# Seven-product multiplication extended to the fourth sweep, with the pinned diagonal blocks given up to make room for its operand sums

A Trainium2 kernel in raw Bass, reviewed for correctness before it was run.

## The reference

~~~python
import numpy as np
import jax
import jax.numpy as jnp
def _softmax(x, axis=-1):
    return jax.nn.softmax(x, axis=axis)
def _gelu(x):
    return jax.nn.gelu(x, approximate=True)
def _silu(x):
    return jax.nn.silu(x)
def _sigmoid(x):
    return jax.nn.sigmoid(x)
def _layernorm(x, axis=-1, eps=1e-05):
    m = jnp.mean(x, axis=axis, keepdims=True)
    v = jnp.var(x, axis=axis, keepdims=True)
    return (x - m) / jnp.sqrt(v + eps)
def _scatter_add(tgt, idx, src, axis=0):
    return tgt.at[idx].add(src)
def _segment_sum(src, seg, n):
    return jax.ops.segment_sum(src, seg, n)
kernel_name = 'mk_adj_preln_d4_adj_r2_058dcc'
def setup_inputs(seed: int=0):
    np.random.seed(seed)
    _w = jnp.asarray
    def _rec_inputs():
        import jax
        import jax.numpy as jnp
        _gk = jax.random.key(seed)
        x = -0.000929 + 1 * jax.random.normal(jax.random.fold_in(_gk, 1), (8192, 64), jnp.float32)
        _a = jax.random.bernoulli(jax.random.fold_in(_gk, 2), 0.00195312, (8192, 8192))
        _a = jnp.logical_or(_a, jnp.eye(8192, dtype=bool))
        _af = _a.astype(jnp.float32)
        _af = _af * jax.random.uniform(jax.random.fold_in(_gk, 3), (8192, 8192), jnp.float32, 0.05, 1)
        adj = _af
        return (x, adj)
    x, adj = _rec_inputs()
    def _L0_gnn_setup():
        import jax, jax.numpy as jnp
        import numpy as np
        HOP = 2
        N = 8192
        HIDDEN = 64
        key = jax.random.key(seed)
        k1, k2, k3 = jax.random.split(key, 3)
        user_embs = jax.random.normal(k1, (N, HIDDEN), dtype=jnp.float32)
        adj = jax.random.uniform(k2, (N, N), dtype=jnp.float32)
        limit = float(np.sqrt(6.0 / (2 * HIDDEN + HIDDEN)))
        W = jax.random.uniform(k3, (HOP, 2 * HIDDEN, HIDDEN), dtype=jnp.float32, minval=-limit, maxval=limit)
        return {'user_embs': user_embs, 'adj': adj, 'W': W}
    _L0_gnn_all = _L0_gnn_setup()
    _L0_gnn_in = {k: v for k, v in _L0_gnn_all.items() if k in ('W',)}
    del _L0_gnn_all
    def _L1_gnn_setup():
        import jax, jax.numpy as jnp
        import numpy as np
        N = 8192
        IN_F = 64
        OUT_F = 64
        key = jax.random.key(seed)
        k_x, k_adj, k_w = jax.random.split(key, 3)
        x = jax.random.normal(k_x, (N, IN_F), dtype=jnp.float32)
        adj = jax.random.uniform(k_adj, (N, N), dtype=jnp.float32)
        std = float(np.sqrt(2.0 / (IN_F + OUT_F)))
        weight = jax.random.normal(k_w, (IN_F, OUT_F), dtype=jnp.float32) * std
        bias = jnp.zeros((OUT_F,), dtype=jnp.float32)
        return {'x': x, 'adj': adj, 'weight': weight, 'bias': bias}
    _L1_gnn_all = _L1_gnn_setup()
    _L1_gnn_in = {k: v for k, v in _L1_gnn_all.items() if k in ('weight', 'bias')}
    del _L1_gnn_all
    def _L2_gnn_setup():
        import jax, jax.numpy as jnp
        import numpy as np
        P_DROP = 0.1
        key = jax.random.key(seed)
        k1, k2, k3 = jax.random.split(key, 3)
        N, D = (8192, 64)
        x = jax.random.normal(k1, (N, D), dtype=jnp.float32)
        adj = jax.random.uniform(k2, (N, N), dtype=jnp.float32)
        u = jax.random.uniform(k3, (N, D), dtype=jnp.float32)
        return {'x': x, 'adj': adj, 'u': u}
    _L2_gnn_all = _L2_gnn_setup()
    _L2_gnn_in = {k: v for k, v in _L2_gnn_all.items() if k in ('u',)}
    del _L2_gnn_all
    def _L3_gnn_setup():
        import jax, jax.numpy as jnp
        import numpy as np
        N = 8192
        F = 64
        O = 64
        key = jax.random.key(seed)
        k1, k2, k3 = jax.random.split(key, 3)
        features = jax.random.normal(k1, (N, F), dtype=jnp.float32)
        adj = jax.random.uniform(k2, (N, N), dtype=jnp.float32)
        W = jax.random.normal(k3, (O, 2 * F), dtype=jnp.float32)
        return {'features': features, 'adj': adj, 'W': W}
    _L3_gnn_all = _L3_gnn_setup()
    _L3_gnn_in = {k: v for k, v in _L3_gnn_all.items() if k in ('W',)}
    del _L3_gnn_all
    return {'x': x, 'adj': adj, 'L0_gnn_W': _L0_gnn_in['W'], 'L1_gnn_weight': _L1_gnn_in['weight'], 'L1_gnn_bias': _L1_gnn_in['bias'], 'L2_gnn_u': _L2_gnn_in['u'], 'L3_gnn_W': _L3_gnn_in['W']}
def reference(x, adj, L0_gnn_W, L1_gnn_weight, L1_gnn_bias, L2_gnn_u, L3_gnn_W):
    import jax
    import jax.numpy as jnp
    def _L0_gnn_ref(user_embs, adj, W):
        import jax, jax.numpy as jnp
        import numpy as np
        HOP = 2
        N = 8192
        HIDDEN = 64
        x = user_embs
        for k in range(HOP):
            agg = adj @ x
            x = jnp.tanh(jnp.concatenate([agg, x], axis=1) @ W[k])
        return x
    def _L1_gnn_ref(x, adj, weight, bias):
        import jax, jax.numpy as jnp
        import numpy as np
        N = 8192
        IN_F = 64
        OUT_F = 64
        support = jnp.matmul(x, weight)
        output = jnp.matmul(adj, support)
        return output + bias
    def _L2_gnn_ref(x, adj, u):
        import jax, jax.numpy as jnp
        import numpy as np
        P_DROP = 0.1
        keep = (u >= P_DROP).astype(x.dtype)
        x_drop = x * keep / (1.0 - P_DROP)
        return jnp.matmul(adj, x_drop)
    def _L3_gnn_ref(features, adj, W):
        import jax, jax.numpy as jnp
        import numpy as np
        N = 8192
        F = 64
        O = 64
        deg = jnp.sum(adj, axis=1, keepdims=True)
        neigh = adj @ features / (deg + 1.0)
        data = jnp.concatenate([features, neigh], axis=-1)
        return data @ W.T
    h = jnp.maximum(_layernorm(x, axis=-1), 0.0)
    x = x + _L0_gnn_ref(h, adj, L0_gnn_W)
    h = jnp.maximum(_layernorm(x, axis=-1), 0.0)
    x = x + _L1_gnn_ref(h, adj, L1_gnn_weight, L1_gnn_bias)
    h = jnp.maximum(_layernorm(x, axis=-1), 0.0)
    x = x + _L2_gnn_ref(h, adj, L2_gnn_u)
    h = jnp.maximum(_layernorm(x, axis=-1), 0.0)
    x = x + _L3_gnn_ref(h, adj, L3_gnn_W)
    return x
_drawn_inputs = setup_inputs
def setup_inputs(seed=0):
    import zlib
    import numpy as np
    out = dict(_drawn_inputs(seed))
    spreads = {'L1_gnn_bias': (0.0, 0.444)}
    factors = {}
    for name, (base, spread) in spreads.items():
        noise = np.random.default_rng([zlib.crc32(name.encode()), seed]).standard_normal(out[name].shape)
        drawn = base * np.exp(spread * noise) if base else spread * noise
        out[name] = jnp.asarray(drawn.astype(out[name].dtype))
    for name, factor in factors.items():
        out[name] = (out[name] * factor).astype(out[name].dtype)
    return out
~~~

## The kernel before

This version passed the check below.

Parts that the change does not touch are left out, as marked.

~~~python
import concourse.bass as bass
from concourse import mybir
from contextlib import ExitStack
N = 8192
F = 64
P = 128
BLOCK = 512
NB = N // BLOCK
TPB = BLOCK // P
SQUARE = 32
QUARTERS = P // SQUARE
SQUARES = BLOCK // SQUARE
HALF = BLOCK // 2
NT = N // P
SWEEPS = 5
GROUP = 4
NGROUPS = NT // GROUP
X_LOADS = ((0, 0, 4), (1, 4, 8), (3, 8, 16))
RING = 8
HELD = 3
KEPT = (14, 15)
FILL_UP = {2: (6, 7, 8, 9, 10, 11, 12, 13), 4: (7, 8, 9, 10, 11, 12, 13)}
FILLS = {2: (1, 1, 3, 1, 1, 1), 4: (3, 1, 2, 1, 0, 0)}
FILL_DOWN = (1, 3, 4, 5, 6, 2, 7, 8, 9)
RETAINED = tuple((NB - 1, j) for j in range(HELD))
FILL_LAST = tuple((NB - 1, j) for j in (1, 2, 3, 4, NB - 1))
DEGREES_LATER = (0,)
DEGREES_AT = 10
DEGREES_BELOW_EARLY = (1, 2)
FILL_HELD = (1, 2)
SHARE = 1.0
TOGETHER = 2
READY_AT = 4
SEVENS = {2: {8: 3, 7: 4, 6: 4, 5: 5, 4: 6, 3: 6, 2: 6, 1: 6}}
SEVENS_FIRST = 3
EPS = 1e-5
P_DROP = 0.1
WITH_OWN_OPERAND = (1, 2, 5)
FIRST_CONSTS = 2
LATER_CONSTS = 6
CONSTS_AT = 3
class Row:
    def __init__(self, r):
        self.r = r
        self.sweep = r // NB + 1
        at = r % NB
        upwards = self.sweep in (2, 4, 5)
        self.i = i = NB - 1 - at if upwards else at
        self.half = (self.sweep - 1) % 2
        self.own = self.sweep in WITH_OWN_OPERAND
        self.single = {1: [*range(i + 1, NB), i], 3: [] if i in FILL_DOWN else [i], 5: [*range(i, -1, -1)]}.get(self.sweep, [])
        self.double = {1: [*range(max(0, i - 2), i)], 2: [*range(NB - 1, i, -1)], 3: [*range(i)], 4: [*range(NB - 1, i, -1)]}\
            .get(self.sweep, [])
        self.sevens = []
        sevens = SEVENS.get(self.sweep, {}).get(i, 0)
        if sevens:
            self.sevens = self.double[:sevens]
            plain = self.double[sevens:]
            order, rest = plain[:SEVENS_FIRST], plain[SEVENS_FIRST:-1]
            for n, j in enumerate(self.sevens):
                order.append(j)
                if n and rest:
                    order.append(rest.pop(0))
            self.double = order + rest + plain[-1:]
ROWS = [Row(r) for r in range(SWEEPS * NB)]
ROW_OF = {(row.sweep, row.i): row for row in ROWS}
class Block:
    def __init__(self, number, row, j, kind, first, last):
        self.number, self.row, self.j, self.kind, self.first, self.last = number, row, j, kind, first, last
        self.seven = kind == "double" and j in row.sevens
def make_plan():
    plan, count = [], [0]
    def extend(steps):
        for step in steps:
            if callable(step):
                step()
            else:
                plan.append(step)
    def blocks(row, js, kind, at=None):
        for n, j in enumerate(js):
            extend((at or {}).get(n, []))
            whole = {"single": row.single, "double": row.double}.get(kind, js)
            plan.append(("block", Block(count[0], row, j, kind, j == whole[0], j == whole[-1])))
            count[0] += 1
        extend((at or {}).get(len(js), []))
    def late(sweep, i, js, taken=True):
        blocks(ROW_OF[sweep, i], js, "late")
        taking = ("added", plan[-1][1])
        if taken:
# ... lines 90 to 94 left out
    def row_of(row, post_at, hoisted=False, between=None):
        n_single = 0 if hoisted else len(row.single)
        total = n_single + len(row.double)
        before = [("post", ROWS[row.r - 1])] if row.r % NB or row.sweep == SWEEPS else []
        if row.double:
            post_at = min(post_at, total - 1)
        at = {n: [] for n in range(total + 1)}
        if n_single == 0:
            at[0].append(("first", row))
        if row.own:
            at[min(1, n_single)].append(("turn", row))
        at[min(post_at, total)] += before
        for n in range(1, total + 1):
            at[n] += between(row.i, n) if between else []
        if row.sweep == 4 and row.i == DEGREES_AT:
            at[min(2, total)].append(("degree", row))
        if n_single:
            at[n_single].insert(0, ("first", row))
        if row.double:
            at[total].append(("doubles", row))
            if n_single:
                blocks(row, row.single, "single", {n: at[n] for n in range(n_single)})
            blocks(row, row.double, "double", {n - n_single: at[n] for n in range(n_single, total + 1)})
        else:
            blocks(row, row.single, "single", at)
    def upwards(sweep, between=None):
        bottom, before = ROW_OF[sweep, NB - 1], ROW_OF[sweep - 1, NB - 1]
        fill = [*FILL_UP[sweep]]
        fills = FILLS[sweep]
        def fill_with(n, taken=True):
            takings = []
            for _ in range(n):
                i = fill.pop()
                takings.append(late(sweep, i, [i], taken))
            return takings
        taking = late(sweep, NB - 2, [NB - 2], False)
        plan.append(("post", before))
        plan.append(taking)
        takings = fill_with(fills[0], False)
        plan.extend(takings[:2])
        late(sweep, NB - 1, [NB - 1])
        if bottom.own:
            plan.append(("turn", bottom))
        plan.append(("first", bottom))
        plan.extend(takings[2:])
        takings = fill_with(fills[1], False)
        if bottom.own:
            plan.extend(takings)
        plan.append(("post", bottom))
        if not bottom.own:
            plan.extend(takings)
        fill_with(fills[2])
        for i in range(NB - 2, -1, -1):
            row = ROW_OF[sweep, i]
            if i >= NB - 4:
                plan.append(("first", row))
                turning = [("turn", row)] if row.own else []
                if i == NB - 2:
                    plan.extend(turning)
                if i < NB - 2 and fills[NB - i]:
                    takings = fill_with(fills[NB - i], False)
                    plan.append(("post", ROWS[row.r - 1]))
                    plan.extend(takings)
                    plan.extend(turning)
                    if i == NB - 3:
                        fill_with(fills[NB - i + 1])
                    blocks(row, row.double, "double")
                else:
                    blocks(row, row.double, "double", {1: [("post", ROWS[row.r - 1])] if i < NB - 2 else []})
                plan.append(("doubles", row))
            else:
                row_of(row, 1, between=between)
    def downwards(row):
        if row.i >= 1 and row.i - 1 not in FILL_UP[row.sweep + 1] and row.i - 1 not in KEPT:
            late(row.sweep + 1, row.i - 1, [row.i - 1])
    for row in ROWS[:NB]:
        groups = [(k, [row.i - 1]) for k in range(row.i + 2, NB)] if row.i else []
        at_first = min(1, len(row.single) - 1)
        begin = 3 if row.i == 1 else 2
        starts = [min(begin + c, len(row.single) - 1) for c in range(len(groups))]
        for n, j in enumerate(row.single):
            plan.append(("block", Block(count[0], row, j, "single", n == 0, n == len(row.single) - 1)))
            count[0] += 1
            if n == (at_first if row.r else NB // 2):
                if row.r:
                    plan.append(("post", ROWS[row.r - 1]))
                plan.append(("turn", row))
            for start, (k, js) in zip(starts, groups):
                if start == n:
                    early(k, js)
        plan.append(("first", row))
        if row.double:
            blocks(row, row.double, "double")
            plan.append(("doubles", row))
        downwards(row)
    upwards(2)
    first, second, third = ROWS[2 * NB: 2 * NB + 3]
    fill = [*FILL_DOWN]
    late(3, fill[0], [fill[0]])
    plan.append(("post", ROWS[2 * NB - 1]))
    takings = [late(3, i, [i], False) for i in fill[1:4]]
    plan.extend(takings[:2])
    blocks(first, first.single, "single")
    plan.append(("first", first))
    plan.extend(takings[2:])
    taking = late(3, fill[4], [fill[4]], False)
    plan.append(("post", first))
    plan.append(taking)
    for i in fill[5:8]:
        late(3, i, [i])
    blocks(second, second.double, "double")
    plan.append(("doubles", second))
    downwards(second)
    plan.append(("post", second))
    blocks(third, third.double[:1], "double")
    late(3, fill[8], [fill[8]])
    blocks(third, third.double[1:], "double")
    plan.append(("doubles", third))
# ... lines 213 to 219 left out
    def of_sweep_5(i, n):
        done = i + 1 if n >= READY_AT else i + 2
        def some():
            due[0] += 1 / SHARE
            ready = {k: [j for j in js if j >= done and (k, j) not in FILL_LAST] for k, js in open_blocks.items()}
            while due[0] >= TOGETHER and any(ready.values()):
                k = max(ready, key=lambda k: (min(len(ready[k]), TOGETHER), max([0, *ready[k]]), k))
                js = ready.pop(k)[:TOGETHER]
                due[0] -= len(js)
                open_blocks[k] = [j for j in open_blocks[k] if j not in js]
                late(SWEEPS, k, js)
        def own():
            if i < DEGREES_AT and n in (3, 5) and unturned and unturned[0].i >= done:
# ... lines 233 to 236 left out
    for row in ROWS[4 * NB:]:
        row.single = open_blocks[row.i]
        steps = []
        if row.i == NB - 1 or row.i == NB - 2 or row.i % 2:
            steps = [("post", of) for of in unposted]
            unposted = []
        unposted.append(row)
        if len(row.single) == 1:
            blocks(row, row.single, "single")
            plan.append(("first", row))
            plan.extend(steps)
        else:
            blocks(row, row.single, "single", {1: steps})
            plan.append(("first", row))
        if row.i == 13:
# ... lines 252 to 259 left out
def with_sevens(plan):
    combined, new, steps, owed = set(), {}, [], None
    for row in ROWS:
        columns = [(row.sweep, j) for j in row.sevens if (row.sweep, j) not in combined]
        combined.update(columns)
        if columns:
            new[ROW_OF[row.sweep, row.i + 1].r] = columns
    for what, of in plan:
        row = of.row if what == "block" else of
        if what == "block" and of.kind == "double":
            if not of.first and new.get(row.r):
                steps.append(("combine", new[row.r].pop(0)))
            if row.sevens:
                blocks = [b for kind, b in plan if kind == "block" and b.row is row and b.seven]
                together = 2 if row.sweep == 2 else 1
                if of.first:
                    steps.extend(("sums7", b) for b in blocks[:together])
                if of.j == row.double[2]:
                    steps.extend(("sums7", b) for b in blocks[together:2])
        steps.append((what, of))
        if what == "block" and of.seven:
            n = blocks.index(of)
            if n + 2 < len(blocks):
                steps.append(("sums7", blocks[n + 2]))
            if of is blocks[-1]:
                steps.append(("mix", row))
        if owed and what == "block" and of.number == owed[1]:
            steps.append(("mixed", owed[0]))
            owed = None
        if what == "doubles" and of.sevens:
            owed = of, used(of, "double", plan) + 1
    return steps
def used(row, kind, plan):
    return next(b.number for what, b in plan if what == "block" and b.row is row and b.kind == kind and b.last) + 1
PLAN = with_sevens(make_plan())
BLOCKS = [block for what, block in PLAN if what == "block"]
ADDED = [last for what, last in PLAN if what in ("added", "added_both")]
DEGREE_BLOCKS = [
    b for b in BLOCKS
    if b.row.sweep == 1 and b.kind == "single" and (b.row.i not in DEGREES_LATER or b.j == b.row.i)
    or b.row.sweep == 1 and b.kind == "double" and b.row.i in DEGREES_BELOW_EARLY
    or b.row.sweep == 2 and b.kind == "double" and b.row.i in DEGREES_LATER
    or b.row.sweep == 3 and b.kind == "double" and b.row.i not in DEGREES_BELOW_EARLY]
DEGREE_GROUPS = len({b.row.r for b in DEGREE_BLOCKS})
PARTS = 3
def degree_part(row):
    return row.sweep - 1
class Load:
    def __init__(self, place, slot, turn, first):
        self.place, self.slot, self.turn, self.uses = place, slot, turn, [first]
def make_loads():
    loads, of, kept, held, retained, turns = [], [], {}, {}, {}, {}
    for b in BLOCKS:
        i, j = b.row.i, b.j
        if i == j and i in KEPT and i in kept:
            load = kept[i]
            load.uses.append(b)
        elif i == j and b.kind == "late" and b.row.sweep < SWEEPS and i in held:
            load = held.pop(i)
            load.uses.append(b)
        elif (i, j) in retained:
            load = retained[i, j]
            load.uses.append(b)
        else:
            place = "ring"
            if i == j and i in KEPT:
                place = "kept"
            elif i == j and (b.kind == "single" and b.row.sweep in (1, 3) and i not in FILL_UP[b.row.sweep + 1]
                             or b.kind == "late" and b.row.sweep == 3 and i in FILL_HELD):
                place = "held"
            elif b.row.sweep == 3 and (i, j) in RETAINED:
                place = "held"
            n = turns[place] = turns.get(place, -1) + 1
            size = {"ring": RING, "held": HELD, "kept": len(KEPT)}[place]
            load = Load(place, n % size, n // size, b)
            loads.append(load)
            if place == "kept":
                kept[i] = load
            elif place == "held" and i == j:
                held[i] = load
            elif place == "held":
                retained[i, j] = load
        of.append(load)
    return loads, of
LOADS, LOAD_OF = make_loads()
SEVEN_ROWS = [row for row in ROWS if row.sevens]
SEVEN_BLOCKS = [b for b in BLOCKS if b.seven]
COMBINED = [of for what, of in PLAN if what == "combine"]
def rows_with_doubles(r):
    return sum(bool(row.double) for row in ROWS[: r + 1])
def rows_with_first(r):
    return sum(bool(row.single or not row.double) for row in ROWS[: r + 1])
def turned_by_tensor(row):
    return row.sweep == 2 and row.i == NB - 1
def closed_by_tensor(row):
    return row.sweep != 4 or row.i > NB - 4
def posts(r):
    return sum(closed_by_tensor(row) for row in ROWS[: r + 1])
def rows_turned_back(r):
    return sum(not closed_by_tensor(row) for row in ROWS[: r + 1])
def rows_with_own(r):
    return sum(turned_by_tensor(row) for row in ROWS[: r + 1])
def rows_in_squares(r):
    return sum(row.own and not turned_by_tensor(row) for row in ROWS[: r + 1])
def added_to(row):
    return max([n + 1 for n, last in enumerate(ADDED) if last.row is row], default=0)
SPARE = [("spare", 0), ("spare", 1)]
SINGLE = [("single_acc", 0), ("single_acc", 1)]
IDLE_FOR = 24
def seven_banks(row):
    return SPARE if row.sweep == 2 and SEVEN_ROWS.index(row) % 2 else SINGLE
def make_places():
    singles = {bank: [] for bank in SINGLE}
    for n, (what, of) in enumerate(PLAN):
        if what == "block" and of.kind == "single" and of.first:
            singles[SINGLE[of.row.r % 2]].append((n, ("single", of.row)))
    taken = {of.r: n for n, (what, of) in enumerate(PLAN) if what == "first"}
    place_of, before, last, first = {}, {}, {}, None
    for n, (what, of) in enumerate(PLAN):
        choices = SPARE
        if what == "block" and of.kind in ("early", "late"):
            if of.first:
                first = n
            if not of.last:
                continue
            use, key = ("added", of), PLAN[first][1].number
            if of.kind == "late":
                choices = SPARE + [bank for bank in SINGLE
                                   if all(taken[row.r] < first if at < first else at > n + IDLE_FOR for at, (_, row) in singles[bank])]
        elif what == "turn" and turned_by_tensor(of) or what == "degree":
            use, key = (what, of), (what, of.r)
        elif what == "block" and of.kind == "single" and of.first:
            use, key, choices = ("single", of.row), ("single", of.row.r), [SINGLE[of.row.r % 2]]
        elif what == "block" and of.seven and of.j == of.row.sevens[0]:
            before["seven", of.row.r] = [last[bank][1] for bank in seven_banks(of.row) if bank in last]
            last.update((bank, (n, ("seven", of.row))) for bank in seven_banks(of.row))
            continue
        else:
            continue
        bank = min(choices, key=lambda bank: last.get(bank, (-1,))[0])
        place_of[key] = bank
        if use[0] == "added":
            place_of["taken", of.number] = bank
        before[key] = [last[bank][1]] if bank in last else []
        last[bank] = (n, use)
    return place_of, before
PLACE_OF, USED_BEFORE = make_places()
def make_begun():
    begun, fresh, held_over, count = set(), set(), {}, 0
    for what, of in PLAN:
        if what in ("added", "added_both"):
            for sweep in (1, 2) if what == "added_both" else (of.row.sweep,):
                if (sweep, of.row.i) not in begun:
                    fresh.add(("added", count, sweep))
                begun.add((sweep, of.row.i))
            count += 1
        elif what == "doubles":
            if (of.sweep + 1, of.i) not in begun:
                fresh.add(("doubles", of.r, of.sweep + 1))
            begun.add((of.sweep + 1, of.i))
        elif what == "first":
            held_over[of.r] = (of.sweep, of.i) in begun
    return fresh, held_over
FRESH, HELD_OVER = make_begun()
def gnn_kernel(nc, adj, x, w_both, w_own, bias, u, identity, ones, out):
    f32 = mybir.dt.float32
    ALU = mybir.AluOpType
    ACT = mybir.ActivationFunctionType
    ctx = ExitStack()
    with ctx:
        def sb(name, shape):
            return ctx.enter_context(nc.sbuf_tensor(name, shape, f32))
        def bank(name):
            return ctx.enter_context(nc.psum_tensor(name, [P, BLOCK], f32))
        def sem(name):
            return ctx.enter_context(nc.semaphore(name))
        double_acc = [bank(f"double_acc{i}") for i in range(2)]
        single_acc = [bank(f"single_acc{i}") for i in range(2)]
        natural = [bank(f"natural{i}") for i in range(2)]
        spare = [bank(f"spare{i}") for i in range(2)]
        ring = sb("ring", [P, RING, TPB * BLOCK])
        held = sb("held", [P, HELD, TPB * BLOCK])
        kept = sb("kept", [P, len(KEPT), TPB * BLOCK])
        operand = sb("operand", [P, NT, 2 * F])
        partial = sb("partial", [P, NB, BLOCK])
        resid = sb("resid", [P, NT, F])
        w_stack = sb("w_stack", [P, SWEEPS, F])
        bias_sb = sb("bias_sb", [P, F])
        ident = sb("ident", [P, P])
        fold_sb = sb("fold_sb", [P, P])
        lane = sb("lane", [P, SQUARE])
        stack = sb("stack", [P, 2, BLOCK])
        scaled = sb("scaled", [P, 2, TPB, F])
        deg_part = sb("deg_part", [P, 2 * BLOCK])
        deg_quarter = sb("deg_quarter", [P, PARTS, NB, SQUARES])
        deg_plus = sb("deg_plus", [P, NB, TPB])
        rdeg = sb("rdeg", [P, NT])
        keep = sb("keep", [P, TPB, F])
        for_layer = sb("for_layer", [P, 2, TPB, F])
        tanh_out = for_layer
        u_in = for_layer
        centred = sb("centred", [P, GROUP, F])
        by_node = sb("by_node", [P, TPB, F])
        stats = sb("stats", [P, 2, GROUP, 6])
        moments = sb("moments", [P, 2, GROUP, 2])
        sd = sb("sd", [P, 2, GROUP])
        rsd = sb("rsd", [P, GROUP])
        eps = sb("eps", [P, 1])
        banks = {"spare": spare, "single_acc": single_acc}
        def bank_of(key):
            name, n = PLACE_OF[key]
            return banks[name][n]
        def seven_of(row):
            return [banks[name][n] for name, n in seven_banks(row)]
        held_flat = held[:, :, :].rearrange("p s e -> p (s e)")
        mixing = {2: scaled[:, :, :, :].rearrange("p s t f -> p (s t f)"), 4: for_layer[:, :, :, :].rearrange("p s t f -> p (s t f)")}
        def block_sums(b):
            at = SEVEN_BLOCKS.index(b) % 2 * 3 * BLOCK
            return [held_flat[:, at + n * BLOCK:at + (n + 1) * BLOCK].rearrange("p (t i) -> p t i", t=2) for n in range(3)]
        def operand_sums(sweep, j):
            at = 6 * BLOCK + (NB - 1 - j) * 8 * F
            return [held_flat[:, at + n * 2 * F:at + (n + 1) * 2 * F].rearrange("p (t f) -> p t f", t=2) for n in range(4)]
        places = {"ring": ring, "held": held, "kept": kept}
        loaded = {"ring": [sem(f"ring_loaded{i}") for i in range(RING)],
                  "held": [sem(f"held_loaded{i}") for i in range(HELD)],
                  "kept": [sem(f"kept_loaded{i}") for i in range(len(KEPT))]}
        x_loaded = [sem(f"x_loaded{i}") for i in range(len(X_LOADS))]
        first_consts = sem("first_consts")
        later_consts = sem("later_consts")
        u_loaded = [sem(f"u_loaded{i}") for i in range(2)]
        out_stored = [sem(f"out_stored{i}") for i in range(2)]
        eps_set = sem("eps_set")
        blocks_used = sem("blocks_used")
        turned = sem("turned")
        posted = sem("posted")
        half_taken = sem("half_taken")
        half_posted = sem("half_posted")
        half_done = sem("half_done")
        turned_back = sem("turned_back")
        deg_summed = sem("deg_summed")
        deg_turned = sem("deg_turned")
        fold_made = sem("fold_made")
        deg_squared = sem("deg_squared")
        deg_cleared = sem("deg_cleared")
        step = sem("step")
        deg_added = sem("deg_added")
        deg_folded = sem("deg_folded")
        first_taken = sem("first_taken")
        partial_added = sem("partial_added")
        added_taken = sem("added_taken")
        sums_ready = sem("sums_ready")
        natural_taken = sem("natural_taken")
        deg_taken = sem("deg_taken")
        var_ready = sem("var_ready")
        first_ready = sem("first_ready")
        norm_ready = sem("norm_ready")
        partial_saved = sem("partial_saved")
        own_ready = sem("own_ready")
        own_scaled = sem("own_scaled")
# ... lines 519 to 527 left out
        def data_of(b):
            load = LOAD_OF[b.number]
            return places[load.place][:, load.slot, :]
        def wait_loaded(wait_ge, b):
            load = LOAD_OF[b.number]
            wait_ge(loaded[load.place][load.slot], 16 * (load.turn + 1))
        def wait_saved(wait_ge, r):
            first = rows_with_doubles(min(r, NB - 1))
# ... lines 536 to 562 left out
        def _(sp):
            last_in = {}
            for n, load in enumerate(LOADS):
                b = load.uses[0]
                for piece, (at, first, end) in enumerate(X_LOADS):
                    if at == n:
                        cut = slice(first * GROUP, end * GROUP)
                        sp.dma_start(resid[:, cut, :], x[:, cut, :]).then_inc(x_loaded[piece], 16)
                old = last_in.get((load.place, load.slot))
                if old:
                    sp.wait_ge(blocks_used, old.uses[-1].number + 1)
                    if old.uses[0] in DEGREE_BLOCKS:
                        sp.wait_ge(deg_added, DEGREE_BLOCKS.index(old.uses[0]) + 1)
                if load.place == "held" and old and b.row.sweep == 3:
                    sp.wait_ge(blocks_used, max(seven.number for seven in SEVEN_BLOCKS if seven.row.sweep == 2) + 1)
                last_in[load.place, load.slot] = load
                sp.dma_start(places[load.place][:, load.slot, :], adj[b.row.i, b.j])\
                    .then_inc(loaded[load.place][load.slot], 16)
        @block.gpsimd
        def _(pool):
# ... lines 583 to 589 left out
        def _(pe):
# ... lines 591 to 597 left out
            def one_product(b, acc):
# ... lines 599 to 604 left out
                return last
            def single(b):
                if b.first:
                    wait_place(("single", b.row.r))
                return one_product(b, single_acc[b.row.r % 2])
            def wait_place(key):
                for what, of in USED_BEFORE[key]:
                    if what == "added":
                        wait_new(added_taken, ADDED.index(of) + 1)
                    elif what == "turn":
                        wait_new(own_ready, rows_with_own(of.r))
                    elif what == "single":
                        wait_new(first_taken, rows_with_first(of.r))
                    elif what == "seven":
# ... lines 619 to 661 left out
            def early_or_late(b):
                if b.first:
                    wait_place(b.number)
                    group_bank[0] = bank_of(b.number)
                return (two_products if b.kind == "early" else one_product)(b, group_bank[0])
            def turn(row):
                wait_new(later_consts, 16 * LATER_CONSTS)
# ... lines 669 to 676 left out
            def post(row):
# ... lines 678 to 698 left out
                acc = natural[row.r % 2]
                stacked = partial[:, row.i, :] if row.sweep == SWEEPS else stack[:, row.r % 2, :]
                for t in range(TPB):
                    if row is ROWS[-1] and t == TPB // 2:
# ... lines 703 to 720 left out
            for what, of in PLAN:
                if what == "block":
                    wait_operand(wait_new, of.row.sweep, of.j)
                    if of.kind in ("double", "early"):
                        wait_operand(wait_new, of.row.sweep + 1, of.j)
                    wait_loaded(wait_new, of)
                    multiply = {"single": single, "double": double, "early": early_or_late, "late": early_or_late}
                    multiply[of.kind](of).then_inc(blocks_used, 1)
                elif what == "turn" and turned_by_tensor(of):
                    turn(of)
# ... lines 731 to 735 left out
        def _(act):
# ... lines 737 to 741 left out
            def scale_own(row):
                wait_operand(act.wait_ge, row.sweep, row.i)
                act.wait_ge(deg_taken, 1)
                if row.r >= (SWEEPS - 1) * NB + 2:
                    act.wait_ge(squares_ready, rows_in_squares(row.r - 2))
                for t in range(TPB):
# ... lines 748 to 757 left out
            def load_constants():
                act.dma_start(w_stack[upper, 2:SWEEPS:2, :], w_both[upper, 2:SWEEPS:2, :]).then_inc(later_consts, 16)
                act.dma_start(w_stack[upper, 1, :], w_own[lower, 0, :]).then_inc(later_consts, 16)
                act.dma_start(w_stack[lower, 1:4:2, :], w_both[lower, 1:4:2, :]).then_inc(later_consts, 16)
# ... lines 762 to 766 left out
            for what, row in PLAN:
                if what in ("block", "added", "added_both", "combine", "sums7", "mixed"):
                    continue
                slot = row.r % 2
# ... lines 771 to 778 left out
                elif what == "doubles" and row.sweep > 1:
                    act.wait_ge(blocks_used, used(row, "double", PLAN))
                    other = half_of(1 - row.half)
                    nc.scalar.copy(partial[other, row.i, :], double_acc[slot][other, :]).then_inc(partial_saved, 1)
                elif what == "scale" or what == "turn" and row.sweep == SWEEPS and row is not ROWS[-1]:
                    scale_own(row)
                elif what == "turn" and turned_by_tensor(row):
# ... lines 786 to 790 left out
                elif what == "post":
# ... lines 792 to 798 left out
                    if row.sweep in (2, 3, 4):
                        deviation(TPB, 0)
                    if row.sweep == SWEEPS:
                        if row is ROWS[-1]:
                            act.wait_ge(half_done, 1)
# ... lines 804 to 814 left out
        def _(dve):
# ... lines 816 to 852 left out
            def add_degrees(n, b):
                acc, data = deg_part[:, :], data_of(b)
                fresh = n == 0 or DEGREE_BLOCKS[n - 1].row is not b.row
                if fresh and n:
                    dve.wait_ge(deg_squared, folds[0])
                wait_loaded(dve.wait_ge, b)
                if fresh:
                    nc.vector.tensor_tensor(acc, data[:, 0:2 * BLOCK], data[:, 2 * BLOCK:], ALU.add)\
                        .then_inc(deg_added, 1)
                else:
                    link(nc.vector.tensor_tensor(acc, acc, data[:, 0:2 * BLOCK], ALU.add))
                    nc.vector.tensor_tensor(acc, acc, data[:, 2 * BLOCK:], ALU.add).then_inc(deg_added, 1)
                dve.wait_ge(deg_added, n + 1)
                if n + 1 == len(DEGREE_BLOCKS) or DEGREE_BLOCKS[n + 1].row is not b.row:
                    folds[0] += 1
                    nc.vector.tensor_tensor(acc[:, 0:BLOCK], acc[:, 0:BLOCK], acc[:, BLOCK:], ALU.add)\
                        .then_inc(deg_folded, 1)
                    dve.wait_ge(deg_folded, folds[0])
                    nc.vector.transpose(acc[:, BLOCK:], acc[:, 0:BLOCK]).then_inc(deg_turned, 1)
                    dve.wait_ge(deg_turned, folds[0])
                    if folds[0] == 1:
                        dve.wait_ge(deg_cleared, 1)
                    nc.vector.reduce_sum(deg_quarter[:, degree_part(b.row), b.row.i, :],
                                         acc[:, BLOCK:].rearrange("p (b c) -> p b c", c=SQUARE),
                                         axis=mybir.AxisListType.X).then_inc(deg_squared, 1)
            def add_to(to, got, fresh):
# ... lines 879 to 881 left out
            def turn_in_squares(row, features=range(F // SQUARE)):
                if row.sweep == SWEEPS:
                    dve.wait_ge(own_scaled, row.r + 1 - (SWEEPS - 1) * NB)
                    before = ROW_OF[SWEEPS - 1, row.i]
                    dve.wait_ge(*((sums_ready, rows_with_doubles(before.r)) if before.double else (first_taken, rows_with_first(before.r))))
                    own, stacked = scaled[:, row.r % 2], partial[:, row.i, :]
# ... lines 888 to 892 left out
                for c in features:
                    at = (1 - row.half) * F + c * SQUARE
                    to = stacked[at:at + SQUARE, :].rearrange("p (t n) -> p t n", t=TPB)
                    for q in range(QUARTERS):
                        part = slice(q * SQUARE, (q + 1) * SQUARE)
# ... lines 898 to 905 left out
            def turn_back(row):
                dve.wait_ge(sums_ready, rows_with_doubles(row.r))
                for c in range(F // SQUARE):
                    at = row.half * F + c * SQUARE
                    sums = stack[at:at + SQUARE, row.r % 2, :].rearrange("p (t n) -> p t n", t=TPB)
                    for q in range(QUARTERS):
                        part = slice(q * SQUARE, (q + 1) * SQUARE)
# ... lines 913 to 915 left out
            def take_first(row):
                if row.double and not row.single:
                    return
                if 2 <= row.r < (SWEEPS - 1) * NB:
# ... lines 920 to 922 left out
                if row.single:
                    dve.wait_ge(blocks_used, used(row, "single", PLAN))
                wait_partial(dve.wait_ge, row)
                if added_to(row):
# ... lines 927 to 940 left out
            def combine(sweep, j):
                if sweep == 2:
                    dve.wait_ge(blocks_used, max(b.number for b in BLOCKS if LOAD_OF[b.number].place == "held" and b.row.sweep <= 2) + 1)
                else:
                    dve.wait_ge(deg_squared, DEGREE_GROUPS)
# ... lines 946 to 1132 left out
def kernel(x, adj, L0_gnn_W, L1_gnn_weight, L1_gnn_bias, L2_gnn_u, L3_gnn_W):
# ... lines 1134 to 1155 left out
    aps = {name: nc.dram_tensor("in_" + name, a.shape, mybir.dt.float32, kind="ExternalInput").ap()
           for name, a in arrays.items()}
    aps["out"] = nc.dram_tensor("out_rows", (P, NT, F), mybir.dt.float32, kind="ExternalOutput").ap()
# ... lines 1159 to 1163 left out
~~~

## The change

The change uses the seven-product scheme in more places: up to eight columns per row in the second sweep, and for the first time rows 8 to 1 of the fourth sweep. The two permanently kept diagonal blocks (14 and 15) are dropped, and their space becomes `sums7`, which holds the block sums and two columns of operand sums. The other sweep-4 operand sums go to the finished `deg_part` and a small `more_sums`, because `held` carries retained blocks in that sweep. Late groups of the last sweep are confined to the spare PSUM banks, so that the single banks are free for the seven products.

~~~diff
--- before.py
+++ after.py
@@ -17,9 +17,9 @@
 NGROUPS = NT // GROUP
 X_LOADS = ((0, 0, 4), (1, 4, 8), (3, 8, 16))
 RING = 8
 HELD = 3
-KEPT = (14, 15)
+AT_BOTTOM = (14, 15)
 FILL_UP = {2: (6, 7, 8, 9, 10, 11, 12, 13), 4: (7, 8, 9, 10, 11, 12, 13)}
 FILLS = {2: (1, 1, 3, 1, 1, 1), 4: (3, 1, 2, 1, 0, 0)}
 FILL_DOWN = (1, 3, 4, 5, 6, 2, 7, 8, 9)
 RETAINED = tuple((NB - 1, j) for j in range(HELD))
@@ -30,9 +30,9 @@
 FILL_HELD = (1, 2)
 SHARE = 1.0
 TOGETHER = 2
 READY_AT = 4
-SEVENS = {2: {8: 3, 7: 4, 6: 4, 5: 5, 4: 6, 3: 6, 2: 6, 1: 6}}
+SEVENS = {2: {8: 3, 7: 4, 6: 4, 5: 5, 4: 6, 3: 7, 2: 8, 1: 8}, 4: {8: 3, 7: 4, 6: 5, 5: 5, 4: 5, 3: 5, 2: 5, 1: 5}}
 SEVENS_FIRST = 3
 EPS = 1e-5
 P_DROP = 0.1
 WITH_OWN_OPERAND = (1, 2, 5)
@@ -164,9 +164,9 @@
                 plan.append(("doubles", row))
             else:
                 row_of(row, 1, between=between)
     def downwards(row):
-        if row.i >= 1 and row.i - 1 not in FILL_UP[row.sweep + 1] and row.i - 1 not in KEPT:
+        if row.i >= 1 and row.i - 1 not in FILL_UP[row.sweep + 1] and row.i - 1 not in AT_BOTTOM:
             late(row.sweep + 1, row.i - 1, [row.i - 1])
     for row in ROWS[:NB]:
         groups = [(k, [row.i - 1]) for k in range(row.i + 2, NB)] if row.i else []
         at_first = min(1, len(row.single) - 1)
@@ -307,36 +307,30 @@
 class Load:
     def __init__(self, place, slot, turn, first):
         self.place, self.slot, self.turn, self.uses = place, slot, turn, [first]
 def make_loads():
-    loads, of, kept, held, retained, turns = [], [], {}, {}, {}, {}
+    loads, of, held, retained, turns = [], [], {}, {}, {}
     for b in BLOCKS:
         i, j = b.row.i, b.j
-        if i == j and i in KEPT and i in kept:
-            load = kept[i]
-            load.uses.append(b)
-        elif i == j and b.kind == "late" and b.row.sweep < SWEEPS and i in held:
+        if i == j and b.kind == "late" and b.row.sweep < SWEEPS and i in held:
             load = held.pop(i)
             load.uses.append(b)
         elif (i, j) in retained:
             load = retained[i, j]
             load.uses.append(b)
         else:
             place = "ring"
-            if i == j and i in KEPT:
-                place = "kept"
-            elif i == j and (b.kind == "single" and b.row.sweep in (1, 3) and i not in FILL_UP[b.row.sweep + 1]
+            if i == j and (b.kind == "single" and b.row.sweep in (1, 3) and i not in FILL_UP[b.row.sweep + 1]
+                             and (b.row.sweep, i) not in ((3, 14), (3, 15))
                              or b.kind == "late" and b.row.sweep == 3 and i in FILL_HELD):
                 place = "held"
             elif b.row.sweep == 3 and (i, j) in RETAINED:
                 place = "held"
             n = turns[place] = turns.get(place, -1) + 1
-            size = {"ring": RING, "held": HELD, "kept": len(KEPT)}[place]
+            size = {"ring": RING, "held": HELD}[place]
             load = Load(place, n % size, n // size, b)
             loads.append(load)
-            if place == "kept":
-                kept[i] = load
-            elif place == "held" and i == j:
+            if place == "held" and i == j:
                 held[i] = load
             elif place == "held":
                 retained[i, j] = load
         of.append(load)
@@ -382,9 +376,9 @@
                 first = n
             if not of.last:
                 continue
             use, key = ("added", of), PLAN[first][1].number
-            if of.kind == "late":
+            if of.kind == "late" and of.row.sweep < SWEEPS:
                 choices = SPARE + [bank for bank in SINGLE
                                    if all(taken[row.r] < first if at < first else at > n + IDLE_FOR for at, (_, row) in singles[bank])]
         elif what == "turn" and turned_by_tensor(of) or what == "degree":
             use, key = (what, of), (what, of.r)
@@ -438,9 +432,10 @@
         natural = [bank(f"natural{i}") for i in range(2)]
         spare = [bank(f"spare{i}") for i in range(2)]
         ring = sb("ring", [P, RING, TPB * BLOCK])
         held = sb("held", [P, HELD, TPB * BLOCK])
-        kept = sb("kept", [P, len(KEPT), TPB * BLOCK])
+        sums7 = sb("sums7", [P, 8 * BLOCK])
+        more_sums = sb("more_sums", [P, 8 * F])
         operand = sb("operand", [P, NT, 2 * F])
         partial = sb("partial", [P, NB, BLOCK])
         resid = sb("resid", [P, NT, F])
         w_stack = sb("w_stack", [P, SWEEPS, F])
@@ -474,16 +469,18 @@
         held_flat = held[:, :, :].rearrange("p s e -> p (s e)")
         mixing = {2: scaled[:, :, :, :].rearrange("p s t f -> p (s t f)"), 4: for_layer[:, :, :, :].rearrange("p s t f -> p (s t f)")}
         def block_sums(b):
             at = SEVEN_BLOCKS.index(b) % 2 * 3 * BLOCK
-            return [held_flat[:, at + n * BLOCK:at + (n + 1) * BLOCK].rearrange("p (t i) -> p t i", t=2) for n in range(3)]
+            return [sums7[:, at + n * BLOCK:at + (n + 1) * BLOCK].rearrange("p (t i) -> p t i", t=2) for n in range(3)]
         def operand_sums(sweep, j):
-            at = 6 * BLOCK + (NB - 1 - j) * 8 * F
-            return [held_flat[:, at + n * 2 * F:at + (n + 1) * 2 * F].rearrange("p (t f) -> p t f", t=2) for n in range(4)]
-        places = {"ring": ring, "held": held, "kept": kept}
+            n, at = NB - 1 - j, (NB - 1 - j) * 8 * F
+            place = held_flat
+            if sweep == 4:
+                place, at = ((sums7, (6 + n) * BLOCK), (sums7, (6 + n) * BLOCK), (deg_part, 0), (deg_part, BLOCK), (more_sums, 0))[n]
+            return [place[:, at + n * 2 * F:at + (n + 1) * 2 * F].rearrange("p (t f) -> p t f", t=2) for n in range(4)]
+        places = {"ring": ring, "held": held}
         loaded = {"ring": [sem(f"ring_loaded{i}") for i in range(RING)],
-                  "held": [sem(f"held_loaded{i}") for i in range(HELD)],
-                  "kept": [sem(f"kept_loaded{i}") for i in range(len(KEPT))]}
+                  "held": [sem(f"held_loaded{i}") for i in range(HELD)]}
         x_loaded = [sem(f"x_loaded{i}") for i in range(len(X_LOADS))]
         first_consts = sem("first_consts")
         later_consts = sem("later_consts")
         u_loaded = [sem(f"u_loaded{i}") for i in range(2)]
~~~

## The check

The check is the build for the chip, then a run in the instruction-level simulator with its race detector on. The run must end, and the outputs must be finite and agree with the reference within bounds. The ways it can end:

A. it passes
B. a data race: two accesses to the same memory (SBUF, PSUM or DRAM) that nothing orders, a PSUM bank conflict among them
C. a semaphore race: a wait that different increments can meet, or an increment or clear that is not ordered with a wait and can change what the wait sees
D. deadlock or hang: instructions wait on each other for ever, whether the build finds the cycle, the simulator stops, or the run times out
E. NaN or inf turns up in an output or on the way
F. wrong values: finite, but they differ from the reference by more than the check allows
G. a read of memory that was never written or still holds another tile's data, or an access out of bounds
H. the build refuses the kernel: no space, an operand or instruction that the hardware rules do not allow, or a check of the builder such as low-precision accumulation
I. the chip stops the program with an error

## The review, before the run

**SBUF space.** This is a tight place. The listed tensors come to 53,101 floats per partition: `ring` 16384, `held` 6144, `sums7` 4096, `more_sums` 512, `operand` and `partial` 8192 each, `resid` 4096, and the rest. That is 212,404 bytes. The Trainium skill's SBUF page gives 224 − 16, about 208 KiB, usable on trn2, or about 212,800 bytes. About 400 bytes remain, and padding `rsd` and `eps` takes little. It fits, narrowly.

**Indices.**
- Block sums use two slots of 3·BLOCK, which is `sums7[0:3072]`.
- Sweep-4 columns 15 and 14 use `sums7` at 6·BLOCK and 7·BLOCK, ending at exactly 4096.
- Columns 13 and 12 fill `deg_part` (1024), and column 11 fills `more_sums` (512). The largest sweep-4 count is 5, so the five-entry tuple suffices.
- Sweep 2 reaches column 8 (n = 7), ending at 4096 of 6144 in `held_flat`.

**`held`.**
- Sweep 1 now loads 0–5, 14 and 15 there, into slots 0,1,2,0,1,2,0,1. Blocks 14 and 15 are popped by `late(2,14)` and `late(2,15)`.
- The sweep-2 `combine` waits for the highest block placed in `held` with sweep ≤ 2. That maximum now covers both lates, so the sums cannot overwrite them. The combines begin in row 9, later in the plan, so this wait cannot block itself.
- Degree reads of those blocks are on DVE and end with `dve.wait_ge(deg_added, n + 1)`.
- Sweep-3 reloads wait for the last sweep-2 seven block. Every slot has an `old`, so the wait is always issued.
- Excluding (3,14) and (3,15) sends those diagonals to the ring. They do not take slots needed by the `RETAINED` loads.

**`deg_part` reuse.** The sweep-4 combine waits `deg_squared` for all `DEGREE_GROUPS`. Degree blocks end in sweep 3, before row 9 of sweep 4. The later degree step takes its data from `deg_quarter`.

**PSUM.** In sweep 4 `seven_banks` always returns `SINGLE`. Sweep-4 rows have no singles, and the late fills of sweep 4 come before row 8. The interleaved late groups now have `of.row.sweep == SWEEPS` and stay in `SPARE`. Without that restriction they could have landed in a bank with open seven-product sums. `USED_BEFORE` records the previous use of both banks, and sweep 5's first singles see `("seven", row)` as the earlier use.

**Ring lookahead.** This is the doubtful ordering, because DVE waits for a load ahead of PE. From `s_n` to `s_{n+2}` there are at most four double steps and about four late blocks, five at worst, so the distance is 8 or 9 against `RING = 8`. At 9, PE must run one block past `s_n`. If that opens a late group, its spare bank was last used two groups earlier, and that group's `added` step is already behind DVE. At row start the distance is at most 7, since sweep 4 prefetches one block there. No cycle results.

**Combine scheduling.** Row 9 has five non-first blocks for three columns, and later rows add at most one column. Both operand halves of each column are posted by then.

**Mixing.** Sweep 4 uses `for_layer`, whose dropout inputs belong to the posts of sweep 3. `mixed` comes two blocks after the row ends. A late group for row i+1 is only ready at n ≥ 4 of row i, so the add follows `mixed`. The mix code itself is not shown. Sweeps 2 and 4 both have `half` = 1, so the sweep-2 path that passed should apply.

**Names and numerics.** `kept` is gone from every shown line, and `places` and `loaded` agree. More fp32 sums and differences add only small rounding error.

Least trust: the unseen sweep-4 side of mix and mixed (races on `for_layer` and `partial`), then the SBUF margin.

A 79%, B 6%, C 1%, D 4%, E 1%, F 3%, G 1%, H 5%, I 0%.

Forecast: A

## The result

The version deadlocked.

~~~text
DeadlockException: Deadlock detected!
simulate(): machine quiescent with 5 timeline(s) still parked — deadlock:
  core 0 I-11137: parked on SemWait { wait: SyncWait { sync_type: semaphore, id: 121, ant_name: Some("blocks_used"), wait_mode: sem_ge_imm, wait_value: Some(624), wait_reg: None }, receive_overhead_ns: 4 }
  core 0 I-1528: parked on SemWait { wait: SyncWait { sync_type: semaphore, id: 121, ant_name: Some("blocks_used"), wait_mode: sem_ge_imm, wait_value: Some(616), wait_reg: None }, receive_overhead_ns: 0 }
  core 0 I-16074: parked on SemWait { wait: SyncWait { sync_type: semaphore, id: 121, ant_name: Some("blocks_used"), wait_mode: sem_ge_imm, wait_value: Some(616), wait_reg: None }, receive_overhead_ns: 11 }
  core 0 I-17303: parked on SemWait { wait: SyncWait { sync_type: semaphore, id: 96, ant_name: Some("barrier_Pool_Activation_PE_DVE_SP_gather"), wait_mode: sem_ge_imm, wait_value: Some(4), wait_reg: None }, receive_overhead_ns: 8 }
  core 0 I-8640: parked on SemWait { wait: SyncWait { sync_type: semaphore, id: 155, ant_name: Some("sevens_taken"), wait_mode: sem_ge_imm, wait_value: Some(10), wait_reg: None }, receive_overhead_ns: 12 }
  Core 0: PE waits for DVE, DVE waits for PE.
  Core 0: PE is stuck at I-8640 (EventSemaphore, just before kernel.py:648): sevens_taken (Sem155) is 9 and must be >= 10. DVE I-16188 (TensorTensor, kernel.py:997) would add 1, but comes 77 instructions after I-16074, where DVE is stuck; 5 more instructions would add to it.
  Core 0: DVE is stuck at I-16074 (EventSemaphore, just before kernel.py:963): blocks_used (Sem121) is 615 and must be >= 616. PE I-8654 (Matmult, kernel.py:648) would add 1, but comes 14 instructions after I-8640, where PE is stuck; 184 more instructions would add to it.
  Core 0: ACT is stuck at I-11137 (EventSemaphore, just before kernel.py:775): blocks_used (Sem121) is 615 and must be >= 624. PE I-8654 (Matmult, kernel.py:648) would add 1, but comes 14 instructions after I-8640, where PE is stuck; 184 more instructions would add to it.
  Core 0: SP is stuck at I-1528 (DMACopy, kernel.py:576): blocks_used (Sem121) is 615 and must be >= 616. PE I-8654 (Matmult, kernel.py:648) would add 1, but comes 14 instructions after I-8640, where PE is stuck; 184 more instructions would add to it.
  Core 0: PL is stuck at I-17303 (EventSemaphore, just after kernel.py:585): barrier_Pool_Activation_PE_DVE_SP_gather (Sem96) is 0 and must be >= 4. ACT I-17294 (Drain, just after kernel.py:805) would add 1, but comes 85 instructions after I-11137, where ACT is stuck; 3 more instructions would add to it.
~~~

## The repair

A later version passed the same check. Against the failing version:

~~~diff
--- before.py
+++ after.py
@@ -277,19 +277,19 @@
                 if of.j == row.double[2]:
                     steps.extend(("sums7", b) for b in blocks[together:2])
         steps.append((what, of))
         if what == "block" and of.seven:
             n = blocks.index(of)
             if n + 2 < len(blocks):
                 steps.append(("sums7", blocks[n + 2]))
             if of is blocks[-1]:
                 steps.append(("mix", row))
-        if owed and what == "block" and of.number == owed[1]:
+        if owed and what == "block" and of.number >= owed[1]:
             steps.append(("mixed", owed[0]))
             owed = None
         if what == "doubles" and of.sevens:
             owed = of, used(of, "double", plan) + 1
     return steps
 def used(row, kind, plan):
     return next(b.number for what, b in plan if what == "block" and b.row is row and b.kind == kind and b.last) + 1
 PLAN = with_sevens(make_plan())
 BLOCKS = [block for what, block in PLAN if what == "block"]
~~~

## Why

**The fault.** `with_sevens` can drop the `mixed` step of a row without notice. At the row's `doubles` step it records a block number to wait for:

`owed = of, used(of, "double", plan) + 1`

`used` returns the number of the row's last double block plus one. With L for that last number, `owed[1]` is L + 2. The step is emitted only on an exact match: `if owed and what == "block" and of.number == owed[1]:`.

The scan must therefore meet block L + 2 after it has met `doubles`, and nothing guarantees this. In `row_of` the `between` callables are put into `at[n]` for every n up to `total`, and only afterwards does `at[total].append(("doubles", row))` run. At n = `total` a callable can therefore plan late blocks between the last double block and `doubles`. `some()` releases them up to `TOGETHER = 2` at a time.

With one such pair the plan order is: double L, late L + 1, late L + 2, `doubles`, next row's block L + 3. When L + 2 passes, `owed` does not yet hold this row. When L + 3 comes, L + 3 == L + 2 is false, as it is for every later block. The next row's `doubles` overwrites `owed`, and the `mixed` step is lost.

The comparison is old and was harmless. Sweep 2 is planned by `upwards(2)`, which has no `between`, so block L + 2 always follows `doubles`. The new `SEVENS` entry for sweep 4 puts this code on rows that have late sweep-5 groups between their blocks.

**How the message comes about.** `SEVENS` now gives eight rows in each of two sweeps, so 16 in all. The tool reports `sevens_taken` at 9, one increment at I-16188 and "5 more instructions" that would add to it. That makes 15, one short, if each row adds one.

The wait for 10 fits the tenth row of `SEVEN_ROWS`, sweep 4's row 7. The PE would then be at row 6, which uses the same `SINGLE` banks.

In PE order, the wait at I-8640 comes before I-8654, which would raise `blocks_used` to 616. In DVE order, the wait for 616 at I-16074 comes 77 instructions before I-16188, the next increment of `sevens_taken`. The increment that should have come earlier on DVE is not in its program. The PE therefore waits for DVE and DVE for the PE. The DVE wait fits the third `sums7` of row 6, which reuses the slot of that row's first seven block.

SP waits for the same 616 and ACT for a later `blocks_used` value. Pool waits at the final barrier. All three follow from the stuck PE.

**The repair.** Its only changed line turns `==` into `>=`. The first block after `doubles` then emits `mixed` whenever L + 2 has already passed, and rows without late blocks at the end keep their old place. The step is emitted again, so this is a cure and not a silenced check. The passing run confirms it. Buffers, banks and sums were left as they were.

**Not settled.** The body of `mixed`, the wait at the PE's stuck point and the exact count of late blocks at row 7's end are not printed. Row 7 is inferred from the semaphore values.

## On a chip

The chip would hang as well: each engine has its own instruction stream, and the increment the PE needs lies behind a DVE wait that only the PE can meet. This rests on the tool's message and on the Trainium skill's page "Debugging Trainium Hangs", which names an unsatisfiable set of semaphore waits as a cause of kernel hangs; no chip run is shown.

## The review in hindsight

The wrong step is "`mixed` comes two blocks after the row ends." It took the emission of `mixed` for granted and counted from the row's end, as if `doubles` directly followed the last double block.

Three printed places show otherwise. `owed[1]` is counted from the last double block, `owed` is given a row only at `doubles`, and in `row_of` the `between` steps of `at[total]` stand before `doubles`. The review had already reckoned with late groups interleaved in these rows. Placing one pair at n = `total` gives L + 1, L + 2, `doubles`, L + 3, and the equality fails.

The step "so the sweep-2 path that passed should apply." was about the mix code, which the repair left alone, and nothing shown speaks against it there. It does not extend to the plan. Sweep 2 is planned by `upwards(2)` with no `between`, so it never exercised this order.

The review's ring lookahead count also concluded "No cycle results", but it looked only for cycles among steps that are present, not for a step that is missing. It did name the sweep-4 side of mix and mixed as least trusted, though for races, and gave D 4%.

## What to carry to other kernels

When a schedule generator emits a step on an exact match with a computed position, check that the position cannot pass before the condition is armed; a "first at or after" test still emits the step when the position has passed, provided that some block follows before the condition is armed for the next row. When a scheme that worked in one phase is extended to another, list what the new phase interleaves that the old one did not. Count the increments of each semaphore over the whole program against the waits: here the tool's counts make 15 where 16 rows, at one each, call for 16.
